# A change to a kernel

A Trainium2 kernel in raw Bass. Each change is traced through the code before it is run; then its result is given, and at the end why.

## The inputs

From the reference program:

~~~python
kernel_name = 'mk_gnn_resnorm_d2_gnn_r32_cf1a9b'
~~~

The reference program's inputs, by name, type and shape:

~~~text
x: float32 [3125, 128]
src: int32 [100000]
dst: int32 [100000]
L0_gnn_W_l0: float32 [128, 128]
L0_gnn_b_l0: float32 [128]
L0_gnn_W_r0: float32 [128, 128]
L0_gnn_W_l1: float32 [128, 128]
L0_gnn_b_l1: float32 [128]
L0_gnn_W_r1: float32 [128, 128]
L1_gnn_W_in: float32 [128, 256]
L1_gnn_b_in: float32 [256]
L1_gnn_router_W: float32 [3, 512, 8]
L1_gnn_router_b: float32 [3, 8]
L1_gnn_weak_W: float32 [3, 4, 256, 256]
L1_gnn_weak_b: float32 [3, 4, 256]
L1_gnn_strong_W1: float32 [3, 4, 256, 512]
L1_gnn_strong_b1: float32 [3, 4, 512]
L1_gnn_strong_W2: float32 [3, 4, 512, 256]
L1_gnn_strong_b2: float32 [3, 4, 256]
L1_gnn_conf_W: float32 [3, 256, 1]
L1_gnn_conf_b: float32 [3, 1]
L1_gnn_W_out: float32 [256, 128]
L1_gnn_b_out: float32 [128]
~~~

## The kernel

This version passes the check below. Parts that the changes do not touch are left out, as marked.

~~~python
from contextlib import ExitStack
import concourse.bass as bass
from concourse import mybir
from concourse.alu_op_type import AluOpType as ALU
ACT = mybir.ActivationFunctionType
F32 = mybir.dt.float32
F32R = mybir.dt.float32r
BF16 = mybir.dt.bfloat16
I32 = mybir.dt.int32
U32 = mybir.dt.uint32
EPE = mybir.EngineType.PE
EDVE = mybir.EngineType.DVE
EPOOL = mybir.EngineType.Pool
EACT = mybir.EngineType.Activation
P = 128
N = 3125
E = 100000
S = 25
CE = 125
C = E // CE
CP = 100
CJ = C // CP
W = 4
NW = S * P // W
WC = W * S
T = C + NW
G = 8
B16 = 16
RS = 8
GA = 4 * WC
PAD = 512 - GA
NOH = 4
NST = 2
EC = (NST + 1) * WC
FAR = 384
TP = 400
ABSENT_DST = 8000
NB = 5
TB = S // NB
BN = TB * P
HN = BN // 2
NK = 5
SK = S // NK
D = 128
H = 256
NL = 3
NE = 8
NS = 4
FT = 512 // P
GROUPS = ((0, 3), (3, 5))
LN_EPS = 1e-5
FIRST_DVE = (0, 2, 3, 4)
ESP = mybir.EngineType.SP
AX = mybir.AxisListType.X
CAP = 3328
XW = 264
M = 256
SLOTS = 32
SMALLS = 8
BIGS = SLOTS - SMALLS
PLAIN = BIGS
LOAD = 4
EARLY = 7
NWD = 4 * NS + 1
FW = 3 * D + 2
PAIRS = ((0, 2), (2, 4), (4, 5))
UNITS = ((0, 1), (1, 2), (2, 3), (3, 5), (5, 10), (10, 15), (15, 20), (20, 25))
def build(nc, x, src, dst, Wl0, bl0, Wr0, Wl1, bl1, Wr1, W_in, b_in, router_W, router_b, weak_W, weak_b,
          strong_W1, strong_b1, strong_W2, strong_b2, conf_W, conf_b, W_out, b_out, out):
    with ExitStack() as ctx:
        def sb(name, shape, dt):
            return ctx.enter_context(nc.sbuf_tensor(name, shape, dt))
        def sem(name):
            return ctx.enter_context(nc.semaphore(name))
        def dram(name, shape, dt):
            return nc.dram_tensor(name, shape, dt, kind="Internal").ap()
# ... lines 77 to 83 stand in the diff
        arena = sb("arena", [P, 103900], BF16)
        used = [0, P]
        def carve(shape, dt, rows=P):
            n = 1
            for k in shape:
                n *= k
            cols = n * (1 if dt == BF16 else 2)
            a = arena[0:rows, used[0]:used[0] + cols]
            used[0] += cols
            assert used[0] <= 103900, used[0]
            a = a if dt == BF16 else a.bitcast(dt)
            names = "abcd"[:len(shape)]
            if len(shape) > 1:
                a = a.rearrange(f"p ({' '.join(names)}) -> p {' '.join(names)}", **dict(zip(names[1:], shape[1:])))
            return a
        adj = carve([NW * WC], BF16)
        build_from = used[0]
        zeros_b = carve([P], BF16)
        iota2 = carve([P, 2], BF16)
        lo_of = carve([T], BF16, CE)
        lead_of = carve([T // G * NST], BF16, CE)
        loc_of = carve([T // G * (G - NST)], BF16, CE)
        iota_e = carve([EC, 2], BF16)
        w_off = carve([T // G], I32, 1)
        w_rel = carve([T // G * (G - NST)], I32, 1)
        oh1 = carve([NOH, B16 // 2, P, 2], BF16, CE)
        wf = oh1[0:1].rearrange("p b n c z -> p (b n c z)")[:, 0:2 * T].bitcast(F32)
        first_w = carve([8, WC], BF16)
        tables_from = used[0]
        step_no = carve([T], F32)
        wdiff = carve([TP], F32, CE)
        iota_f = carve([P], F32)
        ones_b = carve([512], BF16)
        first = carve([10, CE], BF16, 1)
        starts = first[:, 0:8].rearrange("o (h k) e -> o h k e", h=2)
        last_w = carve([CJ], I32, CP)
        chunk_no = carve([CJ], I32, CP)
        chunk_end = carve([CJ], F32, CP)
        passed = carve([TP // G + 1], F32, CE)
        prior = carve([TP // G + 1], F32, 1)
        lead = carve([TP // G, NST], F32, CE)
        lead_far = carve([TP // G, NST], F32, CE)
        tables_to = used[0]
        used[0] = tables_from
        oh2 = carve([NOH, B16 // G * (G - NST) // 2, WC, 2], BF16, CE)
        ohe = carve([2, B16 // G, EC, 2], BF16, CE)
        assert tables_to <= used[0]
        EK = 2 * CJ * CE * 2
        used[0] = NW * WC - (5 * EK + 2 * CJ * TP)
        tail_from = used[0]
        edge_src = carve([2, CJ, CE], I32, CP)
        edge_dst = carve([2, CJ, CE], I32, CP)
        key_a = carve([2, CJ, CE], I32, CP)
        key_b = carve([2, CJ, CE], I32, CP)
        deltas_from = used[0]
        delta = carve([4, CJ, CE], BF16, CP)
        past = carve([2, CJ, TP], BF16, CP)
        assert used[0] == NW * WC
        used[0] = build_from
        ring = carve([NK, SK, BN], BF16)
        x_all_from = used[0]
        x_all = carve([S, D], F32)
        aggx = x_all[:, 0:TB].rearrange("p t d -> p (t d)")
        used[0] = x_all_from + 2 * S * D
        wlr = [carve([2 * D], F32) for _ in range(2)]
        bl_b = carve([D], F32)
        used[0] = 0
        parts0 = carve([S, FW], BF16)
        sums = carve([TB, FW], F32)
        turned4 = carve([4, P], F32)
        rest = carve([TB, D], F32)
        assert used[0] <= BN * SK * NK
        used[0] = BN * SK * NK
        parts1 = carve([S, 3 * D], BF16)
        z1 = carve([S, D], F32)
        assert used[0] <= 2 * BN * SK * NK
        features = (parts0, parts1, parts0)
        used[0] = BN * SK * NK
        pay_b = carve([2, TB, XW], F32)
        used[0] = S * 2 * H * 2 - 2 * SK * BN
        early = carve([2, SK, BN], BF16)
        assert used[0] == S * 2 * H * 2
        halves = nc.alloc_sbuf_tensor_at("halves", [P, S, 2, H], F32R, offset=arena_at)
        weights_from = used[0]
        w1 = carve([3 * NS, 2, M], F32)
        w2 = carve([NS, FT, H], F32)
        weights_to = used[0]
        used[0] = weights_from
        w1f = carve([23 * 2 * M], F32)
        one_w = w1f[:, 20 * 2 * M:22 * 2 * M].rearrange("p (f n) -> p f n", f=FT)
        no_w = w1f[:, 22 * 2 * M:23 * 2 * M]
        b2 = carve([NS + 1, H], F32)
        hblk = carve([TB, H], F32)
# ... lines 177 to 179 left out
        tmp = carve([TB, H], F32)
        w_ins = carve([2, H + 10], F32)
        x_logits = carve([S, 10], F32)
        w_out = carve([2, D], F32)
        b_outb = carve([D], F32)
        b_inb = carve([H], F32)
        pay = carve([2, TB, XW], F32)
        winT = carve([2, P], F32)
        binm = carve([2, P], F32)
        wide = carve([2, SLOTS * NE], F32)
        tj = carve([8, SLOTS], F32)
        valid = carve([SLOTS, 2], F32)
        lost = carve([SLOTS, 2], F32)
        cnt = carve([5, NE], F32)
        rk = carve([TB, NE], F32)
        tabs = carve([6, SLOTS], I32, 1)
        by_slot = carve([6, SLOTS], I32, 1)
# ... lines 197 to 215 left out
        h_new = nc.alloc_sbuf_tensor_at("h_new", [P, S, H], F32, offset=arena_at + 2 * used[0])
        used[0] += 2 * S * H
# ... lines 218 to 226 left out
        w1s = carve([2, 2, 2, M], F32)
        xsl = carve([3, 2, XW], F32)
        xsT = carve([2, 2, M], F32)
        hid = carve([2, FT, M], F32)
        ybuf = carve([2, 2, H], F32)
# ... lines 232 to 246 left out
        slot_no = sb("slot_no", [P, SLOTS], F32)
        fulls = sb("fulls", [P, 25], F32)
        row_no = sb("row_no", [P, 2], F32)
        spare = sb("spare", [P, SLOTS, 2], F32)
        goal = sb("goal", [P, S], F32)
        rcol = sb("rcol", [P, S], F32)
        deg = sb("deg", [P, 2, TB], F32)
        zrow = sb("zrow", [P, XW], F32)
# ... lines 255 to 281 left out
        s_prep = sem("tables_ready")
        s_zx = sem("sorted_rows_zeroed"); s_zrow = sem("zero_row_ready")
# ... lines 284 to 316 left out
            return a[:, b * BN:(b + 1) * BN]
        def tile(a, t):
            return a[:, t * P:(t + 1) * P]
        def blk(p, b):
            return (p - 2) * NB + b
        def slot(p, j):
            return (p - 2) * SLOTS + j
        def column(j):
            return j
        def halves_of(j):
            return 2 if column(j) < BIGS else 1
        def outputs_before(J):
            return sum(halves_of(n % SLOTS) for n in range(J))
        def stored_through(J):
            return 16 * sum(halves_of(n % SLOTS) for n in range(J % 2, J + 1, 2))
        def sums_before(i):
            return TB * (i - NB)
        def turns_before(i):
            return 8 * (i - NB)
        def unit(n, t):
            return TB * n + t
        def chunk(a, k):
            return a[:, k * SK:(k + 1) * SK]
        def parts_of(n):
            a = features[n // NB]
            return chunk(a, n % NB)[:, :, 0:3 * D].rearrange("p t (k d) -> p t k d", d=D)
        def pay_of(p, b):
            return pay_b if p == 2 and b % 2 else pay
        def rows_scattered(eng, blocks):
            for g in range(2):
                n = (blocks + 1 - g) // 2
                if n > 0:
                    eng.wait_ge(a_scat[g], 16 * 2 * TB * n)
        def rows_taken(eng, p, b):
            rows_scattered(eng, blk(p, b) - 1 if p == 2 else blk(p, b))
        def piece_no(p, b, k):
            return (p - 3) * NB * NK + b * NK + k
        def ring_no(p, b, k):
            return (p - 3) * (NB * NK - 2) + b * NK + k - 2
        def turn_bank(j):
            return 4 if j else 0
        def hid_bank(j, f):
            return (5 if j else 1) + f % 2
        def unit_of(t):
            return [t0 <= t < t1 for t0, t1 in UNITS].index(True)
        def group(j):
            g = j - j % LOAD if j < EARLY else EARLY + (j - EARLY) // LOAD * LOAD
            return g, min(g + LOAD, EARLY if j < EARLY else SLOTS)
        def loads(eng, row, j, most):
            return nc.values_load_multi_w_load_instructions(
                by_slot[0:1, row, j:group(j)[1]], engines=(eng,), min_val=0, max_val=most,
                skip_runtime_bounds_check_because="a slot's place in a table")[1]
        by_source = adj.rearrange("p (w s d) -> p s w d", s=S, d=W)
        def lay_out(eng, copy, b, k):
            if b:
                eng.wait_ge(s_dump[k], 16 * b)
                if k < NK - 1:
                    eng.wait_ge(s_piece, (b - 1) * (NK - 1) + k + 1)
                else:
                    eng.wait_ge(s_agg, TB * b)
            n = BN // W
            for s in range(SK):
                ins = copy(ring[:, k, s].rearrange("p (w d) -> p w d", d=W), by_source[:, k * SK + s, b * n:(b + 1) * n])
            ins.then_inc(s_rel[k], 1)
        @block.sync
        def _(sp):
            sp.wait_ge(s_pad, 2)
            for a, b in ((edge_src, src), (edge_dst, dst)):
                sp.dma_start(a[:, 0], b.rearrange("(j p e) -> p j e", p=CP, e=CE)).then_inc(s_in, 16)
                sp.dma_start(a[:, 1, 0:CJ - 1], b[CE:CE + LJ].rearrange("(j p e) -> p j e", p=CP, e=CE)).then_inc(s_in, 16)
                sp.dma_start(a[0:CP - 1, 1, CJ - 1], b[CE + LJ:E].rearrange("(p e) -> p e", e=CE)).then_inc(s_in, 16)
            for l in range(NL):
                for kt in range(4):
                    sp.dma_start(rw[:, l, kt, 0:NE], router_W[l, kt * P:(kt + 1) * P]).then_inc(s_wt, 16)
                for kt in range(2):
                    sp.dma_start(rw[:, l, kt, NE:NE + 1], conf_W[l, kt * P:(kt + 1) * P]).then_inc(s_wt, 16)
                sp.dma_start(rbias[:, l, 0:NE], router_b[l:l + 1].broadcast_to((P, NE))).then_inc(s_wt, 16)
                sp.dma_start(rbias[:, l, NE:NE + 1], conf_b[l:l + 1].broadcast_to((P, 1))).then_inc(s_wt, 16)
                for e in range(NS):
                    sp.dma_start(b1v[:, l, NS + e], strong_b1[l, e].rearrange("(f p) -> p f", p=P), allow_slow_non_contiguous=True).then_inc(s_wt, 16)
# ... lines 397 to 408 stand in the diff
                m = TB - 1 if k == NK - 1 else TB
                n0 = k * BN
                return [(o[:, 0:m], x[n0:n0 + m * P].rearrange("(t p) d -> p t d", p=P))] + ([(o[0:N - (S - 1) * P, m], x[(S - 1) * P:N])] if m < TB else [])
            for k in range(NK):
                if k == NK - 1:
                    sp.wait_ge(s_xpad, 1)
                for o, i in x_rows(chunk(x_all, k), k):
                    sp.dma_start(o, i).then_inc(s_x[k], 16)
                if k == 0:
                    for o, i in ((wlr[0][:, 0:D], Wl0), (wlr[0][:, D:2 * D], Wr0)):
                        sp.dma_start(o, i).then_inc(s_w0, 16)
                    sp.dma_start(bl_b, bl0.unsqueeze(0).broadcast_to((P, D))).then_inc(s_b0, 16)
            for o, i in ((wlr[1][:, 0:D], Wl1), (wlr[1][:, D:2 * D], Wr1)):
                sp.dma_start(o, i).then_inc(s_w1, 16)
            for b in range(NB):
                for k in range(NK):
                    sp.wait_ge(s_rel[k], b + 1)
                    sp.dma_start(adj_d[:, b * NK + k], ring[:, k].rearrange("p s n -> p (s n)")).then_inc(s_dump[k], 16)
                if b == 1:
                    sp.wait_ge(n_taken, unit(NB, 0))
                    sp.dma_start(bl_b, bl1.unsqueeze(0).broadcast_to((P, D))).then_inc(s_w1, 16)
            for g in range(2):
                sp.dma_start(w_ins[:, g, 0:H], W_in).then_inc(s_wt, 16)
            sp.dma_start(w_out, W_out.rearrange("(k p) d -> p k d", p=P)).then_inc(s_wt, 16)
            for o, i in ((b_outb, b_out), (b_inb, b_in)):
                sp.dma_start(o, i.unsqueeze(0).broadcast_to((P, i.shape[0]))).then_inc(s_wt, 16)
            def expert_weights(l):
                for e in range(NS):
                    for g in range(2):
                        sp.dma_start(w1[:, 2 * e + g], strong_W1[l, e][:, g * M:(g + 1) * M].rearrange("(k p) f -> p k f", p=P)).then_inc(s_wexp, 16)
                    sp.dma_start(w1[:, 2 * NS + e], weak_W[l, e].rearrange("(k p) f -> p k f", p=P)).then_inc(s_wexp, 16)
                    sp.dma_start(w2[:, e], strong_W2[l, e].rearrange("(k p) f -> p k f", p=P)).then_inc(s_wexp, 16)
                sp.dma_start(b2[:, 0:NS], strong_b2[l:l + 1].broadcast_to((P, NS, H))).then_inc(s_wexp, 16)
            def pieces(p, b):
                i = NB * p + b
                for k in range(NK):
                    if p == 1 and b == 0:
                        sp.wait_ge(s_dump[k], 16 * NB)
                    if k < NK - 1:
                        sp.wait_ge(s_piece, (i - 1) * (NK - 1) + k + 1)
                    else:
                        sp.wait_ge(s_agg, TB * i)
                    sp.dma_start(ring[:, k].rearrange("p s n -> p (s n)"), adj_d[:, b * NK + k]).then_inc(s_ring[k], 16)
                    if k == NK - 2 and NB < i <= 2 * NB:
                        residual(i - 1 - NB)
            def residual(b):
                if b:
                    sp.wait_ge(n_turn, 2 * (2 * NB + b))
                    sp.wait_ge(s_sst, 16 * b)
                for o, i in x_rows(rblk, b):
                    sp.dma_start(o, i).then_inc(s_ldr, 16)
            for b in range(NB):
                pieces(1, b)
            def early_piece(p, k):
                sp.dma_start(early[:, k].rearrange("p s n -> p (s n)"), adj_d[:, k]).then_inc(e_early[k], 16)
            def expert_piece(p, b, k):
                r = ring_no(p, b, k)
                if b:
                    sp.wait_ge(e_conv, piece_no(p, b, k) - 2)
                sp.dma_start(ring3[:, r % 3].rearrange("p s n -> p (s n)"), adj_d[:, b * NK + k]).then_inc(e_in[r % 3], 16)
            def expert_states(p, b):
                i = blk(p, b)
                if i > NB:
                    sp.wait_ge(a_turn, turns_before(i) - 4)
                sp.dma_start(hblk, h_d[:, b * TB:(b + 1) * TB]).then_inc(a_ldh, 16)
            def slots_in(p):
                if p == 2:
                    sp.wait_ge(s_piece, (3 * NB - 1) * (NK - 1) + 3)
                else:
                    sp.wait_ge(e_conv, piece_no(p, NB - 1, NK - 1) + 1)
                for j in range(SLOTS):
                    J = slot(p, j)
                    if j == 0:
                        rows_scattered(sp, blk(p, NB - 2))
                        sp.wait_ge(b_tab, 2 * (p - 2) + 1)
                    elif j == EARLY:
                        rows_scattered(sp, blk(p, NB))
                        sp.wait_ge(b_tab, 2 * (p - 2) + 2)
                        if p == 3:
                            sp.wait_ge(a_sum, sums_before(blk(p, NB)))
                        if p < 4:
                            for k in range(2):
                                early_piece(p + 1, k)
                    if j == group(j)[0]:
                        at_row = loads(ESP, 0, j, NE * CAP - M)
                    if j > 2:
                        sp.wait_ge(b_yr, outputs_before(J - 2))
                    hv = halves_of(j)
                    sp.dma_start(xsl[:, J % 3, 0:hv], xs_d[bass.ds(at_row[j - group(j)[0]], hv * P)].rearrange("(h p) c -> p h c", p=P)).then_inc(b_xin[J % 3], 16)
            def new_states_in(p, u):
                t0, t1 = UNITS[u]
                if u == 0:
                    for g in range(2):
                        sp.wait_ge(b_sc[g], stored_through(SLOTS * (p - 1) - 2 + g))
                sp.dma_start(h_new[:, t0:t1], h_d[:, t0:t1]).then_inc(c_in[u], 16)
            def final_residual_in(b):
                if b > 1:
                    sp.wait_ge(f_st[b % 2], 16 * (b // 2))
                sp.dma_start(rfin[b % 2], x1_d[:, b * TB:(b + 1) * TB]).then_inc(f_rin[b % 2], 16)
            for p in range(2, 5):
                for b in range(NB):
                    if p == 2:
                        pieces(2, b)
                        if b == 1:
                            sp.wait_ge(n_node, 2 * NB)
                            expert_weights(0)
                    elif p > 2:
                        for k in range(NK):
                            if b:
                                expert_piece(p, b, k)
                        if b == 1:
                            sp.wait_ge(c_lo, len(UNITS) * (p - 2))
                            expert_weights(p - 2)
                        expert_states(p, b)
                slots_in(p)
                for u in range(len(UNITS)):
                    new_states_in(p, u)
                    if 4 <= u < 7 and p < 4:
                        expert_piece(p + 1, 0, u - 2)
            sp.wait_ge(s_sst, 16 * NB)
            for b in range(NB):
                final_residual_in(b)
            sp.wait_ge(f_st[0], 16 * 3 + 16)
            sp.wait_ge(f_st[1], 16 * 2)
        @block.gpsimd
        def _(pool):
            pool.memset(zrow[:, :], 0.0).then_inc(s_zrow, 1)
            pool.nop().then_inc(s_first, 1)
            pool.iota(iota_f[:, :], [[1, P]], base=0, channel_multiplier=0, allow_small_or_imprecise_dtypes=True).then_inc(s_const, 1)
            pool.iota(part_no[:, :], [[0, 1]], base=0, channel_multiplier=1, allow_small_or_imprecise_dtypes=True).then_inc(s_const, 1)
            pool.memset(zeros_b[:, :], 0.0).then_inc(s_const, 1)
            pool.memset(ones_b[:, :], 1.0).then_inc(s_const, 1)
            pool.iota(chunk_no[:, :], [[CP, CJ]], base=0, channel_multiplier=1).then_inc(s_const, 1)
            pool.iota(step_no[:, :], [[1, T]], base=0, channel_multiplier=0, allow_small_or_imprecise_dtypes=True).then_inc(s_const, 1)
            pool.iota(iota2[:, :, :], [[1, P], [0, 2]], base=0, channel_multiplier=0, allow_small_or_imprecise_dtypes=True).then_inc(s_const, 1)
            pool.iota(iota_e[:, :, :], [[1, EC], [-WC, 2]], base=-WC, channel_multiplier=0, allow_small_or_imprecise_dtypes=True).then_inc(s_const, 1)
            pool.wait_ge(s_zero, 3)
            pool.wait_ge(s_tab, 1)
            def adds(i):
                _, off = nc.values_load_multi_w_load_instructions(
                    w_off[0:1, bass.ds(i * RS, RS)], engines=(EPOOL,), min_val=0, max_val=(NW - G - 1) * WC,
                    skip_runtime_bounds_check_because="a window's offset")
                for u in range(RS):
                    pool.wait_ge(s_stage, i * RS + u + 1)
                    pool.wait_ge(s_wide, i * RS + u + 1)
                    pool.wait_ge(s_first, i * RS + u + 1)
                    a = adj[:, bass.ds(off[u], WC)]
                    pool.tensor_tensor(a, first_w[:, u % 8], a, ALU.add).then_inc(s_first, 1)
            with pool.Fori(0, T // G // RS) as i:
                adds(i)
            pool.wait_ge(s_first, T // G + 1)
            pool.wait_ge(s_wide, T // G + 1)
            pool.memset(x_all[:, S - 1], 0.0).then_inc(s_xpad, 1)
            pool.memset(ones_s[:, :], 1.0).then_inc(s_prep, 1)
            pool.iota(eno[:, :], [[1, NE]], base=0, channel_multiplier=0, allow_small_or_imprecise_dtypes=True).then_inc(s_prep, 1)
            for l in range(NL):
                pool.memset(rw[:, l, 2:4, NE:NE + 1], 0.0).then_inc(s_prep, 1)
            pool.iota(cap0[:, :], [[CAP, NE]], base=0, channel_multiplier=0, allow_small_or_imprecise_dtypes=True).then_inc(s_prep, 1)
            pool.iota(nxt[:, :], [[CAP, NE]], base=0, channel_multiplier=0, allow_small_or_imprecise_dtypes=True).then_inc(s_prep, 1)
# ... lines 568 to 574 stand in the diff
                pool.memset(b1v[:, l, 0:NS, 2:FT], 0.0).then_inc(s_prep, 1)
            for k in range(NK):
                pool.wait_ge(s_rel[k], NB)
            pool.memset(no_w, 0.0).then_inc(s_prep, 1)
            pool.memset(one_w, 0.0).then_inc(s_prep, 1)
            pool.memset(b2[:, NS], 0.0).then_inc(s_prep, 1)
            pool.memset(pay[:, :, :, 256:XW], 0.0).then_inc(s_prep, 1)
            for b in range(NB):
                pool.wait_ge(n_node, NB + b + 1)
                pool.dma_start(x1_d[:, b * TB:(b + 1) * TB], rblk).then_inc(s_sst, 16)
                pool.wait_ge(a_h0, b + 1)
                pool.dma_start(h_d[:, b * TB:(b + 1) * TB], hblk).then_inc(a_hst, 16)
            pool.wait_ge(s_zx, 16 * (NE + 1))
            def rows_ready(p, b):
                i = blk(p, b)
                pool.wait_ge(a_pay, i + 1)
                pool.wait_ge(a_pos, i + 1)
            def scatter_tile(p, b, t):
                for k in range(2):
                    pool.indirect_dma_start(xs_d, bass.IndirectOffsetOnAxis(ap=pos[:, b % 2, k, t:t + 1], axis=0), pay_of(p, b)[:, k, t], None).then_inc(a_scat[blk(p, b) % 2], 16)
            def scatter_rows(p, b):
                rows_ready(p, b)
                for t in range(TB):
                    scatter_tile(p, b, t)
            for p in range(2, 5):
                for b in range(NB):
                    if b:
                        scatter_rows(p, b - 1)
                for j in range(SLOTS):
                    if j == 1:
                        rows_ready(p, NB - 1)
                    for t in {1: (0, 1), 2: (2, 3), 3: (4,)}.get(j, ()):
                        scatter_tile(p, NB - 1, t)
                    if j == 0 and p == 2:
                        pool.wait_ge(a_hst, 16 * NB)
                    elif j == 0:
                        pool.wait_ge(a_ldh, 16 * NB * (p - 2))
                    J = slot(p, j)
                    if J:
                        pool.wait_ge(b_sc[(J - 1) % 2], stored_through(J - 1))
                    for h in range(halves_of(j)):
                        pool.wait_ge(b_yr, outputs_before(J) + h + 1)
                        pool.indirect_dma_start(h_rows, bass.IndirectOffsetOnAxis(ap=idx[:, j % 2, h:h + 1], axis=0), ybuf[:, j % 2, h], None,
                                                compute_op=ALU.add).then_inc(b_sc[j % 2], 16)
            for b in range(NB):
                pool.wait_ge(f_done, b + 1)
                last = b == NB - 1
                n0, m = b * BN, TB - 1 if last else TB
                pool.dma_start(out[n0:n0 + m * P].rearrange("(t p) d -> p t d", p=P), rfin[b % 2][:, 0:m]).then_inc(f_st[b % 2], 16)
                if last:
                    pool.dma_start(out[(S - 1) * P:N], rfin[b % 2][0:N - (S - 1) * P, TB - 1]).then_inc(f_st[b % 2], 16)
        @block.vector
        def _(v):
            links = [0]
            def link(ins):
                links[0] += 1
                ins.then_inc(s_v, 1)
                v.wait_ge(s_v, links[0])
            v.memset(edge_src[96:CP, 1, CJ - 1], 0).then_inc(s_pad, 1)
            v.memset(edge_dst[96:CP, 1, CJ - 1], ABSENT_DST).then_inc(s_pad, 1)
            v.wait_ge(s_const, 2)
            link(v.tensor_scalar(ident[:, :], iota_f, part_no[:, 0:1], None, ALU.is_equal))
            link(v.tensor_scalar(tri[:, :], iota_f, part_no[:, 0:1], None, ALU.is_gt))
            link(v.memset(first[:, 8], float(MID)))
            v.memset(prior[:, 0:1], 0.0)
            v.wait_ge(s_const, 6)
            v.wait_ge(s_in, 96)
            link(v.tensor_scalar(key_a[:], edge_src[:], 127, None, ALU.bitwise_and))
            link(v.tensor_tensor(delta[:, 0], key_a[:, 1], key_a[:, 0], ALU.subtract))
            link(v.tensor_copy(starts[:, :, 0], key_a[0:1, 0, 0:CJ:HJ]))
            link(v.tensor_scalar(key_a[:], edge_src[:], 7, 2, ALU.logical_shift_right, ALU.logical_shift_left))
            link(v.tensor_scalar(key_b[:], edge_dst[:], 3, None, ALU.bitwise_and))
            link(v.tensor_tensor(key_a[:], key_a[:], key_b[:], ALU.bitwise_or))
            link(v.tensor_tensor(delta[:, 1], key_a[:, 1], key_a[:, 0], ALU.subtract))
            link(v.tensor_copy(starts[:, :, 1], key_a[0:1, 0, 0:CJ:HJ]))
            link(v.tensor_scalar(key_a[:], edge_dst[:], 5, 3, ALU.logical_shift_right, ALU.logical_shift_left))
            link(v.tensor_tensor(delta[:, 2], key_a[:, 1], key_a[:, 0], ALU.subtract))
            link(v.tensor_copy(starts[:, :, 2], key_a[0:1, 0, 0:CJ:HJ]))
            link(v.tensor_scalar(key_a[:], edge_dst[:], 2, 7, ALU.logical_shift_right, ALU.bitwise_and))
            link(v.scalar_tensor_tensor(delta[:, 3], key_a[:, 1], 1.0, key_a[:, 0], ALU.add, ALU.subtract))
            link(v.tensor_copy(starts[:, :, 3], key_a[0:1, 0, 0:CJ:HJ]))
            link(v.tensor_scalar(last_w[:, :], edge_dst[:, 0, :, CE - 1], 2, None, ALU.logical_shift_right))
            link(v.tensor_tensor(chunk_end[:, :], last_w[:, :], chunk_no[:, :], ALU.add))
            def compare(m):
                if m >= 2:
                    v.wait_ge(s_gath, m - 1)
                for j in moving(m):
                    ins = v.tensor_scalar(past[:, m % 2, j], step_no[0:CP, m * TP:(m + 1) * TP], chunk_end[:, j:j + 1], None, ALU.is_gt)
                ins.then_inc(s_past, 1)
            link(v.memset(passed[:, 0:1], -1.0))
            compare(0)
            for m in range(T // TP):
                t0 = m * TP
                if m + 1 < T // TP:
                    compare(m + 1)
                v.wait_ge(s_gath, m + 1)
# ... lines 671 to 679 left out
                link(v.tensor_tensor(lead, passed[:, 0:nu].unsqueeze(2).broadcast_to((CE, nu, NST)), chunks[:, :, 0:NST], ALU.subtract))
# ... lines 681 to 688 left out
                link(v.tensor_tensor(later, later, prior[:, 0:nu].unsqueeze(2).broadcast_to((1, nu, G - NST)), ALU.subtract))
# ... lines 690 to 699 left out
            def one_hot(oh, iotas, keys, n, cols, ready):
                shape = (CE, n // 2, cols, 2)
                every = iotas[0:CE, 0:cols].unsqueeze(1).broadcast_to(shape)
                v.tensor_tensor(oh, every, keys.rearrange("p (n o z) -> p n o z", z=2, o=1).broadcast_to(shape), ALU.is_equal).then_inc(ready, 1)
# ... lines 704 to 786 left out
            def input_products(b):
# ... lines 788 to 790 left out
                for t in range(TB):
# ... lines 792 to 794 left out
                    v.tensor_tensor(x_logits[:, b * TB + t, 0:NE + 1], bank[:, H:H + NE + 1], rb0[:, :], ALU.add)
                    v.tensor_tensor(hblk[:, t], bank[:, 0:H], b_inb, ALU.add).then_inc(n_taken, 1)
# ... lines 797 to 824 left out
            v.wait_ge(s_prep, 14 + 2 * NL)
# ... lines 826 to 831 left out
            step(v.tensor_copy(one_w[:, 1, P:H], ident[:, :]))
            step(v.tensor_scalar(pad_no, part_no[:, 0:1], -float(N - (S - 1) * P), 0.0, ALU.add, ALU.max))
            step(v.tensor_scalar(real, part_no[:, 0:1], float(N - (S - 1) * P), None, ALU.is_lt))
            step(v.tensor_tensor(upto[:, :, :], eno[:, :].unsqueeze(2).broadcast_to((P, NE, NE)), eno[:, :].unsqueeze(1).broadcast_to((P, NE, NE)), ALU.is_ge))
            v.tensor_copy(binm[:, :, :], binc[:, :].unsqueeze(2).broadcast_to((P, 2, P))).then_inc(s_wcv, 1)
            v.wait_ge(s_wct, 1)
            v.tensor_copy(winT[:, :, :], psum[:, 5, 0:H].rearrange("p (f n) -> p f n", f=2)).then_inc(s_wcv, 1)
            v.wait_ge(s_wcm, 1)
            for g in range(2):
                step(v.tensor_copy(w_ins[:, g, H:H + NE + 1], psum[:, 7, 16 * g:16 * g + NE + 1]))
# ... lines 842 to 849 left out
            step(v.memset(pay_b[:, :, :, 256:XW], 0.0))
            def wide_t(a):
                return a.unsqueeze(2).broadcast_to((P, TB, NE))
            def positions(p, b):
                i = blk(p, b)
                v.wait_ge(a_rank, i + 1)
                step(v.tensor_tensor(rk[:, :, :], psum[:, 7, P:P + TB * NE].rearrange("p (t e) -> p t e", e=NE),
                                     nxt[:, :].unsqueeze(1).broadcast_to((P, TB, NE)), ALU.add))
# ... lines 858 to 869 left out
                v.tensor_copy(pay_of(p, b)[:, :, :, H], g12[:, :, :])
                step(v.tensor_copy(pay_of(p, b)[:, :, :, H + 1], goal[:, b * TB:(b + 1) * TB].unsqueeze(1).broadcast_to((P, 2, TB))))
                v.nop().then_inc(a_pos, 1)
            def logits(p, b):
# ... lines 874 to 876 left out
                if p == 2:
                    mixed = wide[:, 0, 0:TB * (NE + 1)].rearrange("p (t e) -> p t e", e=NE + 1)
                    step(v.tensor_tensor(mixed, hin[:, :].unsqueeze(2).broadcast_to((P, TB, NE + 1)), bag[:, :].unsqueeze(1).broadcast_to((P, TB, NE + 1)), ALU.mult))
# ... lines 880 to 882 left out
                step(v.tensor_tensor(la, lp, rbias[:, l:l + 1].broadcast_to((P, TB, NE + 1)), ALU.add))
                v.nop().then_inc(a_logf, 1)
            def choose(p, b):
# ... lines 886 to 895 left out
                every = eno[:, :].unsqueeze(1).broadcast_to((P, TB, NE))
# ... lines 897 to 909 left out
            def aggregates(p, b):
                i = blk(p, b)
                for t in range(TB):
                    v.wait_ge(e_part, (i - NB) * TB + t + 1)
                    v.scalar_tensor_tensor(tmp[:, t], psum[:, t, 0:H], rcol[:, b * TB + t:b * TB + t + 1], tmp[:, t], ALU.mult, ALU.add).then_inc(a_sumf, 1)
            def aggregate_products(b):
# ... lines 916 to 918 left out
                for t in range(TB):
# ... lines 920 to 922 left out
                    v.tensor_tensor(lg[:, t, 0:NE + 1], bank[:, H:H + NE + 1], x_logits[:, b * TB + t, 0:NE + 1], ALU.add)
                    v.scalar_tensor_tensor(pay_of(2, b)[:, 0, t, 0:H], b_inb, hin[:, t:t + 1], bank[:, 0:H], ALU.mult, ALU.add).then_inc(n_taken, 1)
                v.wait_ge(n_taken, unit(n, TB))
                v.nop().then_inc(a_pay0, 1)
            def per_slot(a, width):
                return a.unsqueeze(2).broadcast_to((P, a.shape[1], width))
            def per_expert(a, n):
                return a.unsqueeze(1).broadcast_to((P, n, NE))
            run, fill, ends, taken, size = (cnt[:, k] for k in range(5))
            expert, first_of, off, held, rows, u, strong, w = (tj[:, k] for k in range(8))
            def table_counts():
                step(v.tensor_tensor(run, nxt[:, :], cap0[:, :], ALU.subtract))
                step(v.tensor_scalar(size, run, float(1 - M), None, ALU.add))
                over = wide[:, 0, 0:NE * 13].rearrange("p (e n) -> p e n", n=13)
                step(v.tensor_tensor(over, size.unsqueeze(2).broadcast_to((P, NE, 13)), fulls[:, 0:25:2].unsqueeze(1).broadcast_to((P, NE, 13)), ALU.is_gt))
# ... lines 938 to 942 left out
            def up_to(total, each):
                sums = wide[:, 1, 0:NE * NE].rearrange("p (e n) -> p e n", n=NE)
                step(v.tensor_tensor(sums, upto[:, :, :], each.unsqueeze(1).broadcast_to((P, NE, NE)), ALU.mult))
# ... lines 946 to 959 left out
            def late_units():
                step(v.tensor_tensor(run, nxt[:, :], cap0[:, :], ALU.subtract))
                step(v.scalar_tensor_tensor(run, taken, -float(M), run, ALU.mult, ALU.add))
                over = wide[:, 0, 0:NE * 25].rearrange("p (e n) -> p e n", n=25)
                step(v.tensor_tensor(over, run.unsqueeze(2).broadcast_to((P, NE, 25)), fulls[:, :].unsqueeze(1).broadcast_to((P, NE, 25)), ALU.is_gt))
# ... lines 965 to 969 left out
            def late_ends():
                step(v.tensor_tensor(some_even, slot_no[:, 0:SMALLS:2], odd_to[:, NE - 1:NE].broadcast_to((P, SMALLS // 2)), ALU.is_ge))
                step(v.tensor_reduce(moved_to, some_even, AX, ALU.add))
                step(v.tensor_tensor(moved, pairs_to, moved_to.broadcast_to((P, NE)), ALU.min))
# ... lines 974 to 977 left out
                step(v.scalar_tensor_tensor(small_run, bigs, -float(M), run, ALU.mult, ALU.add))
                step(v.tensor_tensor(small_taken, taken, bigs, ALU.add))
            def late_experts():
                n, n_big = SLOTS - EARLY, BIGS - EARLY
# ... lines 982 to 992 left out
                step(v.tensor_scalar(off[:, n_big:n], off[:, n_big:n], float(P) / M, None, ALU.mult))
# ... lines 994 to 1000 left out
            def table_places(p, early):
                l = p - 2
                j0, n = (0, EARLY) if early else (EARLY, SLOTS - EARLY)
# ... lines 1004 to 1006 left out
                step(v.scalar_tensor_tensor(left, off_n, -float(M), held[:, 0:n], ALU.mult, ALU.add))
                step(v.tensor_tensor(valid[:, some], per_slot(left, 2), row_no[:, :].unsqueeze(1).broadcast_to((P, n, 2)), ALU.is_gt))
                step(v.tensor_tensor(lost[:, some], valid[:, some], spare[:, some], ALU.mult))
                step(v.tensor_tensor(lost[:, some], spare[:, some], lost[:, some], ALU.subtract))
                if not early:
                    step(v.tensor_tensor(off_n, off_n, rows_n, ALU.add))
                step(v.tensor_scalar(u_n, off_n, float(M), None, ALU.mult))
                step(v.scalar_tensor_tensor(u_n, e_n, float(CAP), u_n, ALU.mult, ALU.add))
                step(v.tensor_scalar(tabs[0:1, 0, some], u_n[0:1], float(NE * CAP - M), None, ALU.min))
# ... lines 1016 to 1024 left out
                step(v.tensor_scalar(tabs[0:1, 3, some], w_n[0:1], 10.0, float(FT * H), ALU.add, ALU.mult))
                step(v.tensor_scalar(tabs[0:1, 4, some], w_n[0:1], 4.0, float(H), ALU.add, ALU.mult))
# ... lines 1027 to 1030 left out
            def weights(p, j):
                J = slot(p, j)
                g = group(j)[0]
                if j == g:
                    at_a[p, j], at_b[p, j] = loads(EDVE, 1, j, 22 * 2 * M), loads(EDVE, 2, j, 22 * 2 * M)
                if j > 1:
                    v.wait_ge(b_hid, 4 * (J - 1))
                v.tensor_copy(w1s[:, j % 2, 0].rearrange("p k f -> p (k f)"), w1f[:, bass.ds(at_a[p, g][j - g], 2 * M)])
                v.tensor_copy(w1s[:, j % 2, 1].rearrange("p k f -> p (k f)"), w1f[:, bass.ds(at_b[p, g][j - g], 2 * M)]).then_inc(b_w1, 1)
# ... lines 1040 to 1046 left out
            def slots(p):
# ... lines 1048 to 1051 left out
                for j in range(SLOTS):
                    J = slot(p, j)
                    g = group(j)[0]
                    if j == g:
                        at_b2 = loads(EDVE, 4, j, NS * H)
                    if j + 1 < SLOTS:
# ... lines 1058 to 1062 left out
                    step(v.tensor_tensor(idf[:, j % 2, 0:hv], xsl[:, J % 3, 0:hv, H + 1], valid[:, column(j), 0:hv], ALU.mult))
# ... lines 1064 to 1074 left out
                    for h in range(hv):
                        v.wait_ge(b_y, outputs_before(J) + h + 1)
                        v.tensor_tensor(ybuf[:, j % 2, h], psum[:, h, 0:H], b2f[:, bass.ds(at_b2[j - g], H)], ALU.add).then_inc(b_yt, 1)
                        v.wait_ge(b_yt, outputs_before(J) + h + 1)
                        v.tensor_scalar(ybuf[:, j % 2, h], ybuf[:, j % 2, h], xsl[:, J % 3, h, H:H + 1], None, ALU.mult).then_inc(b_yr, 1)
# ... lines 1080 to 1083 left out
            def final(b):
                r = rfin[b % 2]
                for k, (t0, t1) in enumerate(GROUPS):
                    v.wait_ge(f_out, 2 * b + k + 1)
                    v.tensor_tensor(tmp[:, t0:t1, 0:D], psum[:, 6 + k, 0:(t1 - t0) * D].rearrange("p (t d) -> p t d", d=D),
                                    b_outb.unsqueeze(1).broadcast_to((P, t1 - t0, D)), ALU.add).then_inc(f_outf, 1)
# ... lines 1090 to 1140 left out
        def _(act):
            act.nop().then_inc(s_wide, 1)
            def cleared(a, b):
                n = (b - a) // 400
                act.copy(adj[:, a:b].bitcast(F32).rearrange("p (n z) -> p n z", z=200), zrow[:, 0:200].unsqueeze(1).broadcast_to((P, n, 200))).then_inc(s_zero, 1)
# ... lines 1146 to 1206 left out
            def rows(p, b):
                i = blk(p, b)
                if p == 2:
                    act.wait_ge(a_pay0, b + 1)
                    act.copy(pay_of(p, b)[:, 1, :, 0:H], pay_of(p, b)[:, 0, :, 0:H]).then_inc(a_pay, 1)
# ... lines 1212 to 1214 left out
                act.copy(pay[:, 0, :, 0:H], tmp)
                act.copy(pay[:, 1, :, 0:H], tmp).then_inc(a_pay, 1)
# ... lines 1217 to 1221 left out
            def slot_rows(p, j):
# ... lines 1223 to 1225 left out
                act.copy(xsT[:, j % 2, :, 0:n], psum[:, turn_bank(j), 0:2 * M].rearrange("p (f n) -> p f n", f=2)[:, :, 0:n]).then_inc(b_xT, 1)
# ... lines 1227 to 1300 left out
            def low_sums(p, b):
                i = blk(p, b)
                for t in range(TB):
                    act.wait_ge(a_sum, sums_before(i) + t + 1)
                    act.activation(tmp[:, t], psum[:, t, H:2 * H], ACT.Copy, scale=rcol[:, b * TB + t:b * TB + t + 1]).then_inc(e_part, 1)
# ... lines 1306 to 1314 left out
            def slots(p):
                for j in range(SLOTS):
# ... lines 1317 to 1321 left out
                    if p < 4 and SLOTS - 2 * SK <= j < SLOTS - SK:
                        widen_early(p + 1, 0, j - (SLOTS - 2 * SK))
# ... lines 1324 to 1375 left out
        def _(pe):
# ... lines 1377 to 1438 left out
            pe.wait_ge(s_prep, 10 + 2 * NL)
# ... lines 1440 to 1450 left out
            def multiply_tile(n, t):
                u = unit(n, t)
                weights = wlr[n // NB] if n < 2 * NB else w_ins[:, n // NB - 2, 0:H + 10]
# ... lines 1454 to 1527 left out
            def ranks(p, b):
# ... lines 1529 to 1533 left out
                for t in range(TB):
                    mm = pe.matmul(psum[:, 7, P + (t + 1) * NE:P + (TB + 1) * NE], ones_s[:, :],
                                   sel[:, t:t + 1].broadcast_to((P, TB - t, NE)), start=False, stop=(t == TB - 1), skip_group_check=True)
# ... lines 1537 to 1542 left out
            pe.wait_ge(s_prep, 14 + 2 * NL)
# ... lines 1544 to 1547 left out
            def aggregate(p, b):
# ... lines 1549 to 1556 left out
                if b == 0:
# ... lines 1558 to 1561 left out
                    pe.wait_ge(b_yt, outputs_before(SLOTS * (p - 2)))
# ... lines 1563 to 1629 left out
            def slot_places(p, j):
                if j == 0 or j == EARLY:
                    pe.wait_ge(b_tab, 2 * (p - 2) + (2 if j else 1))
                return loads(EPE, 3, j, 20 * 2 * M)
            def slot_turn(p, j):
# ... lines 1635 to 1638 left out
                for f in range(2):
                    for h in range(halves_of(j)):
                        mm = pe.transpose(psum[:, turn_bank(j), f * M + h * P:f * M + (h + 1) * P], xsl[:, J % 3, h, f * P:(f + 1) * P], ident[:, :])
# ... lines 1642 to 1653 left out
            def slot_output(p, j, at_w2):
# ... lines 1655 to 1657 left out
                for f, h in [(f, h) for f in range(FT) for h in range(halves_of(j))]:
                    pe.wait_ge(b_hidf, 4 * J + f + 1)
                    if J and f == 0:
                        pe.wait_ge(b_yt, outputs_before(J - 1) + min(h + 1, halves_of((J - 1) % SLOTS)))
                    mm = pe.matmul(psum[:, h, 0:H], hid[:, j % 2, f, h * P:(h + 1) * P], w1f[:, bass.ds(at_w2 + f * H, H)],
# ... lines 1663 to 1684 left out
            for p in range(2, 5):
# ... lines 1686 to 1701 left out
                for j in range(SLOTS):
# ... lines 1703 to 1705 left out
                    if j + 1 < SLOTS:
# ... lines 1707 to 1710 left out
                    if j + 1 < SLOTS:
# ... lines 1712 to 1735 left out
~~~

## The check

Each version is built for the chip and then run in the instruction-level simulator with its race detector on. The run must end, and the outputs must be finite and agree with the reference within bounds. A version can fail by a data race, a semaphore race, a deadlock, NaN or inf, wrong values, a read of memory that it has not written, or a refusal by the build. The simulator fills memory that was never written with NaN and refuses most reads of bytes that still belong to an earlier tile.

## Change 1, to the kernel above

~~~diff
--- before.py
+++ after.py
@@ -77,7 +77,7 @@
         psum = ctx.enter_context(nc.psum_tensor("psum", [P, 8, 512], F32))
         adj_d = dram("adj_d", [P, NB * NK, SK * BN], BF16)
         x1_d = dram("x1_d", [P, S, D], F32)
-        h_rows = dram("h_rows", [P * S + SLOTS * M, H], F32)
+        h_rows = dram("h_rows", [P * S + M, H], F32)
         h_d = h_rows[0:P * S].rearrange("(p s) f -> p s f", s=S)
         xs_d = dram("xs_d", [NE * CAP, XW], F32)
         arena_at = (nc.sbuf_base + 31) // 32 * 32
@@ -397,12 +397,15 @@
                     sp.dma_start(b1v[:, l, e, 0:2], weak_b[l, e].rearrange("(f p) -> p f", p=P), allow_slow_non_contiguous=True).then_inc(s_wt, 16)
             sp.dma_start(binc[:, :], b_in.rearrange("(f p) -> p f", p=P), allow_slow_non_contiguous=True).then_inc(s_wt, 16)
             sp.wait_ge(s_zrow, 1)
-            for e in range(NE):
-                n = CAP // P
-                sp.dma_start(xs_d[e * CAP:(e + 1) * CAP].rearrange("(p r) c -> p (r c)", p=P).rearrange("p (n z) -> p n z", n=n),
-                              zrow[:, :].unsqueeze(1).broadcast_to((P, n, XW))).then_inc(s_zx, 16)
-            sp.dma_start(h_rows[P * S:P * S + SLOTS * M].rearrange("(p r) f -> p r f", p=P),
-                         zrow[:, 0:H].unsqueeze(1).broadcast_to((P, SLOTS * M // P, H))).then_inc(s_zx, 16)
+            n = CAP // P
+            sp.dma_start(xs_d[0:CAP].rearrange("(p r) c -> p (r c)", p=P).rearrange("p (n z) -> p n z", n=n),
+                          zrow[:, :].unsqueeze(1).broadcast_to((P, n, XW))).then_inc(s_zx, 16)
+            sp.dma_start(h_rows[P * S:P * S + M].rearrange("(p r) f -> p r f", p=P),
+                         zrow[:, 0:H].unsqueeze(1).broadcast_to((P, M // P, H))).then_inc(s_zx, 16)
+            sp.wait_ge(s_zx, 32)
+            for e in range(1, NE):
+                sp.dma_start(xs_d[e * CAP:(e + 1) * CAP].rearrange("(p r) c -> p (r c)", p=P),
+                             xs_d[0:CAP].rearrange("(p r) c -> p (r c)", p=P)).then_inc(s_zx, 16)
             sp.wait_ge(s_first, T // G + 1)
             sp.wait_ge(s_wide, T // G + 1)
             def x_rows(o, k):
@@ -568,7 +571,7 @@
             pool.iota(slot_no[:, :], [[1, SLOTS]], base=0, channel_multiplier=0, allow_small_or_imprecise_dtypes=True).then_inc(s_prep, 1)
             pool.iota(fulls[:, :], [[P, 25]], base=0, channel_multiplier=0, allow_small_or_imprecise_dtypes=True).then_inc(s_prep, 1)
             pool.iota(row_no[:, :], [[P, 2]], base=0, channel_multiplier=1, allow_small_or_imprecise_dtypes=True).then_inc(s_prep, 1)
-            pool.iota(spare[:, :, :], [[M, SLOTS], [P, 2]], base=P * S, channel_multiplier=1, allow_small_or_imprecise_dtypes=True).then_inc(s_prep, 1)
+            pool.iota(spare[:, :, :], [[0, SLOTS], [P, 2]], base=P * S, channel_multiplier=1, allow_small_or_imprecise_dtypes=True).then_inc(s_prep, 1)
             pool.iota(goal[:, :], [[1, S]], base=0, channel_multiplier=S, allow_small_or_imprecise_dtypes=True).then_inc(s_prep, 1)
             pool.memset(sel[:, :, :], 0.0).then_inc(s_prep, 1)
             for l in range(NL):
~~~

### Trace

1. Hunks in order.
 - `h_rows` shrinks from `P * S + SLOTS * M` rows to `P * S + M`, that is from 3200 + 8192 to 3200 + 256 = 3456 rows of 256 fp32.
 - The SP zeroing: a broadcast DMA from `zrow` into `xs_d[0:CAP]`, another into the 256 spare rows, a new `sp.wait_ge(s_zx, 32)`, then seven DRAM-to-DRAM copies of `xs_d[0:CAP]` into the regions of experts 1 to 7, all on `s_zx`.
 - The `spare` iota: slot step `M` becomes 0. Its shape [P, 32, 2] is unchanged.

2. Size and indices. `spare[p, j, h]` is now 3200 + 128*h + p. The least value is 3200 and the greatest is 3200 + 128 + 127 = 3455. `h_rows` has rows 0 to 3455, so the last index is the last row. `h_d = h_rows[0:P * S]` takes rows 0 to 3199 and does not move. The values stay below 2^24 and are exact in fp32. Closed by the declaration's 3456 rows.

3. The iota operand. The pattern is `[[0, SLOTS], [P, 2]]`, 64 elements per partition into an fp32 tile of [P, 32, 2]. A zero step with a count above one is only a repeated value; the destination is the plain `spare[:, :, :]`, with every element written once. It still gives one increment on `s_prep`, so the waits on `10 + 2 * NL` and `14 + 2 * NL` keep their counts. The Trainium skill does not restrict an iota step, but the same builder call carries `[0, 2]` in `iota2`, with the same kind of meaning. No new operand form appears.

4. What `spare` feeds. `lost = valid * spare`, then `lost = spare - lost`, so a valid row gets 0 and an invalid row gets its spare row. `idf` is the goal column times `valid`. The line that joins both into `idx` is left out. If it adds them, as the names indicate, an invalid row p of half h goes to 3200 + 128*h + p, and a valid one goes to its node. No step in this arithmetic relied on the slots having different spare values.

5. Can one indirect DMA now name one row twice? The Trainium skill's DMA page says that indices must be unique within one accumulating DMA. For one `(j, h)` the spare index varies with the partition: 128 distinct rows, all above 3199, while goals are at most 127*25 + 24 = 3199. Valid rows of one expert carry different nodes, which the change leaves alone. Unique within the DMA.

6. Can the two halves of one slot collide? They are issued in the `for h` loop with no wait on `b_sc` between them, so both can be in flight. Half 0 uses 3200 to 3327, half 1 uses 3328 to 3455. These are disjoint, and the `[P, 2]` step that gives this survives.

7. Can two slots collide? This is the real hazard, since slots 0 and 1 formerly had disjoint spare ranges and now share one. The same DMA page warns that an accumulate beside another access of the same bytes loses a write, and that one queue does not order DMAs. The ordering must come from the wait:
`if J: pool.wait_ge(b_sc[(J - 1) % 2], stored_through(J - 1))`.
 - J = 1: waits `b_sc[0]` for `stored_through(0)` = 16*2 = 32. Slot 0 has 2 halves at 16 each, so 32 needs both complete.
 - J = 2: waits `b_sc[1]` for `stored_through(1)` = 32, both halves of slot 1; slot 0 was already awaited at J = 1.
 - J = 24: waits `b_sc[1]` for the 12 odd slots 1 to 23, each of 2 halves: 16*24 = 384. Slot 24 has `column(24) < 24` false, so 1 half.
 - J = 25: waits `b_sc[0]` for even slots 0 to 22 (24 halves) plus slot 24 (1): 16*25 = 400.
 - J = 32, first of the next pass: waits `b_sc[1]` for 12*2 + 4*1 = 28 halves, 448, including slot 31.
 - J = 95, the last: waits `b_sc[0]` through J = 94, 3*28 = 84 halves, 1344.
 At each wait nothing later has been issued on that semaphore, because slot J+1 comes afterwards on Pool. The threshold equals every increment issued so far, so it cannot be met by a later DMA. Slots are fully serial, and this was already needed for top-two nodes that appear in two slots.

8. Do spare contents matter? New states are read through `h_d`, rows 0 to 3199 only. The spare rows gather up to 96 slots of finite junk from `ybuf`, and no printed line reads them as values except the accumulate itself. Rows 3200 to 3455 are zeroed by the `h_rows` DMA, viewed as `(p r) f` with r = 256/128 = 2, against a source of `(P, 2, 256)`. Shapes match and all 256 rows are covered.

9. The zeroing of expert 0. `n = 3328 // 128 = 26`. The destination is 128 x 26*264 = 128 x 6864, split as 26 x 264; the source is `zrow` broadcast to (128, 26, 264). It is the same as the old e = 0 trip. `zrow` is written by Pool's memset and `sp.wait_ge(s_zrow, 1)` remains in front.

10. The new wait. Before it, exactly two DMAs increment `s_zx`, by 16 each. 32 is therefore their full sum and means that both landed; the skill's rule that only the full increment proves landing is met. The copies that also increment `s_zx` are issued only after it, so no other increment can satisfy it. SP stalls only for DMAs already issued, and `zrow` depends on the first Pool instruction, so no cycle forms.

11. The copies. For e = 1 the destination rows are 3328 to 6655; for e = 4, 13312 to 16639; for e = 7, 23296 to 26623, the end of `NE * CAP` = 26624. The source is rows 0 to 3327, never overlapping a destination. Seven copies may run together: they share a source read only and write disjoint regions. Both sides are fp32 [128, 6864], contiguous rows of 27456 bytes, with no cast, on SP, which issues ordinary copies. The row is under 64 KiB and the descriptor count is far from 65,535 per engine. Even a merged contiguous view of 878592 elements has many small divisors. Legal.

12. Consumers. Pool waits `s_zx >= 16 * (NE + 1)` = 144 before any scatter into `xs_d`. New total: 2 + 7 = 9 DMAs, 144. So the wait can be met, and it covers the copies' reads of expert 0's region as well as their writes; a scatter cannot overwrite the source during a copy. The slot loads from `xs_d` come after `a_scat` waits, which come after Pool's wait on 144. The first `h_rows` accumulate is behind it too.

13. Remaining effects. SP's later loads start somewhat later, but are guarded by semaphores. The name `n` in SP's function is set once rather than in a loop; helpers such as `lay_out` set their own. SBUF use is unchanged, and DRAM shrinks.

14. Weighing. The riskiest new access is the accumulate of slot J into the spare rows slot J-1 also used. It is closed by the `stored_through(J - 1)` wait on Pool, with `[P, 2]` separating the halves. The second risk, the copies from `xs_d[0:CAP]`, is closed by `sp.wait_ge(s_zx, 32)` before and the 144 wait after. What remains is the unseen `idx` line. The forecast is that the version passes.

Verdict before the run: it passes the check (chance of passing: 93 in 100).

### Result

The version passed the check. It also gave the right result on a Trainium2 chip.

## Why change 1 passed

A near version produced NaN or inf:

~~~text
NonfiniteError: xs_d has 17952 nan elements, 26.5625%
~~~

From that version to this one:

~~~diff
--- before.py
+++ after.py
@@ -78,5 +78,5 @@
         adj_d = dram("adj_d", [P, NB * NK, SK * BN], BF16)
         x1_d = dram("x1_d", [P, S, D], F32)
-        h_rows = dram("h_rows", [P * S + SLOTS * M, H], F32)
+        h_rows = dram("h_rows", [P * S + M, H], F32)
         h_d = h_rows[0:P * S].rearrange("(p s) f -> p s f", s=S)
         xs_d = dram("xs_d", [NE * CAP, XW], F32)
@@ -398,4 +398,13 @@
             sp.dma_start(binc[:, :], b_in.rearrange("(f p) -> p f", p=P), allow_slow_non_contiguous=True).then_inc(s_wt, 16)
             sp.wait_ge(s_zrow, 1)
+            n = CAP // P
+            sp.dma_start(xs_d[0:CAP].rearrange("(p r) c -> p (r c)", p=P).rearrange("p (n z) -> p n z", n=n),
+                          zrow[:, :].unsqueeze(1).broadcast_to((P, n, XW))).then_inc(s_zx, 16)
+            sp.dma_start(h_rows[P * S:P * S + M].rearrange("(p r) f -> p r f", p=P),
+                         zrow[:, 0:H].unsqueeze(1).broadcast_to((P, M // P, H))).then_inc(s_zx, 16)
+            sp.wait_ge(s_zx, 32)
+            for e in range(1, NE):
+                sp.dma_start(xs_d[e * CAP:(e + 1) * CAP].rearrange("(p r) c -> p (r c)", p=P),
+                             xs_d[0:CAP].rearrange("(p r) c -> p (r c)", p=P)).then_inc(s_zx, 16)
             sp.wait_ge(s_first, T // G + 1)
             sp.wait_ge(s_wide, T // G + 1)
@@ -563,5 +572,5 @@
             pool.iota(fulls[:, :], [[P, 25]], base=0, channel_multiplier=0, allow_small_or_imprecise_dtypes=True).then_inc(s_prep, 1)
             pool.iota(row_no[:, :], [[P, 2]], base=0, channel_multiplier=1, allow_small_or_imprecise_dtypes=True).then_inc(s_prep, 1)
-            pool.iota(spare[:, :, :], [[M, SLOTS], [P, 2]], base=P * S, channel_multiplier=1, allow_small_or_imprecise_dtypes=True).then_inc(s_prep, 1)
+            pool.iota(spare[:, :, :], [[0, SLOTS], [P, 2]], base=P * S, channel_multiplier=1, allow_small_or_imprecise_dtypes=True).then_inc(s_prep, 1)
             pool.iota(goal[:, :], [[1, S]], base=0, channel_multiplier=S, allow_small_or_imprecise_dtypes=True).then_inc(s_prep, 1)
             pool.memset(sel[:, :, :], 0.0).then_inc(s_prep, 1)
@@ -579,4 +588,5 @@
                 pool.wait_ge(a_h0, b + 1)
                 pool.dma_start(h_d[:, b * TB:(b + 1) * TB], hblk).then_inc(a_hst, 16)
+            pool.wait_ge(s_zx, 16 * (NE + 1))
             def rows_ready(p, b):
                 i = blk(p, b)
~~~

A slot loads `hv * P` rows of `xs_d`, up to 256, whether or not scatters filled them. The easiest break was therefore an expert's unfilled tail. The near version has neither the zeroing DMAs nor Pool's wait on `s_zx`. Its message fits one such load: 17952 / 0.265625 = 67584 = 256 * 264, and 17952 / 264 = 68 rows. Likely one slot held 188 written rows and 68 that nothing had written.

In this version `xs_d[0:CAP]` is zeroed from `zrow`. `sp.wait_ge(s_zx, 32)` lets the seven copies start only when both earlier DMAs have landed, and the copies fill rows 3328 to 26623. `pool.wait_ge(s_zx, 16 * (NE + 1))` waits for 144, all nine DMAs, before any scatter. The rule behind both waits, from the DMA page, is that only the full increment shows the data has landed. The near run lacks the fills as well as the waits, so it shows the need for the fills and does not test the waits alone.

The shared spare rows hold by the Pool wait for `stored_through(J - 1)`, which orders slots, and by the `[P, 2]` step, which separates halves. The same page says that unordered accumulates on the same bytes lose a write. The near run kept separate spare rows, so it does not test this part.

The trace in hindsight. The forecast was right. Steps 10 to 12 decided the zeroing, step 7 the shared spare rows. Recounted: last spare row 3455; 384, 400, 448 and 1344 for `b_sc`; 26 * 264 = 6864; nine DMAs give 144. Step 12 closed the order of zeroing and scatters but did not state that slots read rows no scatter fills, which is what the near run shows. Step 4 rested on the left-out line that forms `idx`, and said so. The pass in the simulator and the right result on the chip support that reading without printing the line. The doubt about a zero step in the iota of `spare` is settled: it builds and runs.

To carry over. When a zero fill of DRAM is replaced by copies of a zeroed region, check that source and copies cover every row a fixed-size load can read, that a full-count wait precedes the copies, and that the consumer's wait counts them all. Where accumulating scatters come to share spare rows, find the wait for the previous scatter's full completion.
